# A change to a kernel

A Trainium2 kernel in raw Bass. Each change is traced through the code before it is run; then its result is given, and at the end why.

## The inputs

The reference program's inputs, by name, type and shape:

~~~text
x: float32 [32, 64, 1024]
itok_B_0_7: int32 [32]
L0_cond_W: float32 [1024, 1024]
L0_cond_Wr: float32 [8, 1024]
L0_cond_A: float32 [8, 16, 1024]
L0_cond_B: float32 [8, 1024, 16]
L0_ffn_W: float32 [1024, 1024]
L0_ffn_b: float32 [1024]
L0_ffn_A: float32 [4, 8, 1024]
L0_ffn_Bm: float32 [4, 1024, 8]
L0_ffn_Wr: float32 [4, 1024]
~~~

## The kernel

This version passes the check below. Parts that the changes do not touch are left out, as marked.

~~~python
import concourse.bass as bass
from concourse import mybir
from contextlib import ExitStack
def adaln_ffn_kernel(nc, part_2, part_1, part_3, part_4, tokens, gate_proj, mix_rows, language, out):
    F32 = mybir.dt.float32
    F32R = mybir.dt.float32r
    I32 = mybir.dt.int32
    U32 = mybir.dt.uint32
    ALU = mybir.AluOpType
    ACT = mybir.ActivationFunctionType
    AX = mybir.AxisListType
    P = 128
    BANK = 512
    D = out.shape[1]
    KC = D // P
    HALF = KC // 2
    TILES = out.shape[0] // P
    PAIRS = TILES // 2
    E1 = 8
    ER1 = gate_proj.shape[2] - E1
    R1 = ER1 // E1
    E2 = 4
    MIX = mix_rows.shape[0]
# ... lines 24 to 26 left out
    LANG_BIAS = 5.0
    WIDE = 3 * P
    HB = part_4.shape[2]
    HTAIL = HB - WIDE
    ROWS_A = HALF * P
    MCOLS = 2 * HB
    Z_SECOND = P + SMALL2
    PROJ2_AT = P
    LOGIT2_AT = P + ER2
    TAIL_M = 2 * HTAIL
    PROJ_AT = TAIL_M
    LOGIT_AT = PROJ_AT + ER1
    TAIL = TAIL_M + ER1 + E1
    CUT = (0, 2 * P, HB)
    WARM_UP = 6
    STEPS_F = 7 * HALF
    RING = 6
    Q_P2, Q_P1, Q_P5, Q_P3, Q_P6, Q_P7, Q_P4 = range(7)
    C21, C11, C12, C22 = range(4)
# ... lines 46 to 48 left out
    BANK_A, BANK_B, BANK_C, BANK_D, BANK_T, BANK_U, BANK_V = 3, 0, 1, 2, 4, 6, 7
    FIRST_BANK = (0, 0, 1, 1)
    SECOND_BANK = (2, 3, 6, 7)
    RT_BANK = 4
    ctx = ExitStack()
    with ctx:
        def sb(name, shape, dt=F32):
            return ctx.enter_context(nc.sbuf_tensor(name, shape, dt))
        def sem(name):
            return ctx.enter_context(nc.semaphore(name))
# ... lines 59 to 63 left out
        c_plain = sb("c_plain", [P, 4, HALF, HB])
# ... lines 65 to 93 left out
        with nc.sbuf_tensor("bt_high", [P, KC, P], F32R) as bt_high, \
                nc.sbuf_tensor("bt_low", [P, KC, P], F32R) as bt_low:
            pass
        stage = sb("stage", [P, 2, D])
        IN_W = ROWS_A + P + HB
        with nc.sbuf_tensor("in_1", [P, HALF, IN_W], F32) as in_1, \
                nc.sbuf_tensor("in_2", [P, HALF, IN_W], F32) as in_2, \
                nc.sbuf_tensor("in_3", [P, HALF, 2 * ROWS_A + HB], F32) as in_3, \
                nc.sbuf_tensor("in_4", [P, HALF, HB], F32) as in_4, \
                nc.sbuf_tensor("a_sum", [P, HALF, ROWS_A], F32) as a_sum, \
                nc.sbuf_tensor("a_high", [P, RING, ROWS_A], F32R) as a_high, \
                nc.sbuf_tensor("a_low", [P, RING, ROWS_A], F32R) as a_low, \
                nc.sbuf_tensor("b_high", [P, RING, HB], F32R) as b_high, \
                nc.sbuf_tensor("b_low", [P, RING, HB], F32R) as b_low:
# ... lines 108 to 112 left out
        def block_pair(n, name, highs, lows):
            highs[n] = sb(name + "_high", [P, HALF, WIDE], F32R)
            lows[n] = sb(name + "_low", [P, HALF, WIDE], F32R)
# ... lines 116 to 125 left out
        sums = ctx.enter_context(nc.psum_tensor("sums", [P, 8, BANK], F32))
# ... lines 127 to 129 left out
        a12 = in_2[:, :, 0:ROWS_A]
        a21 = in_3[:, :, 0:ROWS_A]
        a22 = in_3[:, :, ROWS_A:2 * ROWS_A]
        b11 = in_1[:, :, ROWS_A + P:IN_W]
        b21 = in_2[:, :, ROWS_A + P:IN_W]
        b12 = in_3[:, :, 2 * ROWS_A:2 * ROWS_A + HB]
        b22 = in_4[:, :, :]
        s1 = s2 = a_sum[:, :, :]
# ... lines 138 to 140 left out
        A_OF = {Q_P2: a12, Q_P1: a11, Q_P5: s1, Q_P3: s4, Q_P6: s2, Q_P7: s3, Q_P4: a22}
        B_OF = {Q_P2: b21, Q_P1: b11, Q_P5: t1, Q_P3: b22, Q_P6: t2, Q_P7: t3, Q_P4: t4}
        LOW_RANK = {Q_P2: HALF, Q_P1: 0, Q_P5: 0, Q_P3: HALF}
        low_rank_in = {Q_P2: in_2[:, :, ROWS_A:ROWS_A + P], Q_P1: in_1[:, :, ROWS_A:ROWS_A + P]}
        gate_in = c_plain[:, C12, :, :].rearrange("p k c -> p (k c)")[:, 0:KC * (ER1 + E1)]
        mix_in = c_plain[0:MIX, C12, :, :].rearrange("p k c -> p (k c)")[:, KC * (ER1 + E1):KC * (ER1 + E1) + D]
        c0_sum = c_plain[:, C22, 0, :]
        here_1 = [sem(f"here_1_{k}") for k in range(HALF)]
        here_2 = [sem(f"here_2_{k}") for k in range(HALF)]
        here_3 = [sem(f"here_3_{k}") for k in range(HALF)]
        here_4 = [sem(f"here_4_{k}") for k in range(HALF)]
        here_2_first = [sem(f"here_2_first_{i}") for i in range(3)]
        gate_here = sem("gate_here")
        mix_here = sem("mix_here")
        lang_here = sem("lang_here")
# ... lines 156 to 159 left out
        mask_made = sem("mask_made")
        mask_sign = sem("mask_sign")
        expert_made = sem("expert_made")
        first_high = sem("first_high")
        first_low = sem("first_low")
        op_high = sem("op_high")
        op_split = sem("op_split")
        f_s1 = sem("f_s1")
        f_s2 = sem("f_s2")
        f_s3 = sem("f_s3")
        f_s4 = sem("f_s4")
        f_t1 = sem("f_t1")
# ... lines 172 to 174 left out
        stepped = sem("stepped")
        upper_done = sem("upper_done")
        lower_done = sem("lower_done")
        copied_out = sem("copied_out")
# ... lines 179 to 183 left out
        c11_made = sem("c11_made")
        c22_ident = sem("c22_ident")
# ... lines 186 to 246 left out
        def as_f32(t):
            return t.bitcast(F32)
        def bank(n, a=0, b=WIDE):
            return sums[:, n, a:b]
        def both(a, b):
            return sums[:, BANK_T:BANK_T + 2, a:b]
        def z_tail(t):
            return sums[:, BANK_T + t, 0:2 * Z_SECOND].rearrange("p (a c) -> p a c", c=Z_SECOND)[:, :, 0:P]
        def z_tails():
            return both(0, 2 * Z_SECOND).rearrange("p t (a c) -> p t a c", c=Z_SECOND)[:, :, :, 0:P]
        def of_step(n):
            return n // HALF, n % HALF
        def row_sums(dt, p, a=0, b=None):
            b = CUT[p + 1] - CUT[p] if b is None else b
            if p == 0:
                return sums[:, FIRST_BANK[dt], dt % 2 * CUT[1] + a:dt % 2 * CUT[1] + b]
            return sums[:, SECOND_BANK[dt], a:b]
        def rt_sums(p, a=0, b=None):
            b = CUT[p + 1] - CUT[p] if b is None else b
            return sums[:, RT_BANK + p, a:b]
        def two_tiles(lower, p):
            if p == 0:
                return sums[:, FIRST_BANK[2 * lower], :].rearrange("p (t c) -> p t c", t=2)
            n = SECOND_BANK[2 * lower]
            return sums[:, n:n + 2, 0:HB - CUT[1]]
        def two_rows(c, lower, p):
            return c_plain[:, c, 2 * lower:2 * lower + 2, CUT[p]:CUT[p + 1]]
        def wide_of(c):
            return c_plain[:, c, :, 0:WIDE]
        def tail_of(c):
            return c_plain[:, c, :, WIDE:HB]
        def tail_part(t, c):
            h = HALF if c in (C21, C22) else 0
            a = HTAIL if c in (C12, C22) else 0
            return t[:, h:h + HALF, a:a + HTAIL]
        block = ctx.enter_context(nc.Block())
        @block.sync
        def _(sp):
            sp.dma_start(in_2[:, 0, 0:2 * P], part_2[0, :, 0:2 * P]).then_inc(here_2_first[0], 16)
            sp.dma_start(in_2[:, 0, 2 * P:ROWS_A + P], part_2[0, :, 2 * P:ROWS_A + P]).then_inc(here_2_first[2], 16)
            sp.dma_start(in_2[:, 0, ROWS_A + P + CUT[1]:IN_W], part_2[0, :, ROWS_A + P + CUT[1]:IN_W])\
                .then_inc(here_2[0], 16)
            for k in range(1, HALF):
                sp.dma_start(in_2[:, k, :], part_2[k]).then_inc(here_2[k], 16)
            for k in range(HALF):
                sp.dma_start(in_1[:, k, :], part_1[k]).then_inc(here_1[k], 16)
            for k in range(HALF):
                sp.dma_start(in_3[:, k, :], part_3[k]).then_inc(here_3[k], 16)
            for k in range(HALF):
                sp.dma_start(in_4[:, k, :], part_4[k]).then_inc(here_4[k], 16)
            sp.dma_start(gate_in, gate_proj.rearrange("p k c -> p (k c)")).then_inc(gate_here, 16)
            sp.dma_start(mix_in, mix_rows).then_inc(mix_here, 16)
            def load_token(t, odd):
                sp.dma_start(stage[:, odd, :], tokens[t]).then_inc(x_here[odd], 16)
            def load_pair(j):
                sp.wait_ge(s_made, 4 * j)
                for odd in range(2):
                    sp.wait_ge(x_split[odd], j)
                    load_token(2 * j + odd, odd)
            def store(j):
                sp.wait_ge(tails_out, j + 1)
                sp.wait_ge(a_out, j + 1)
                sp.wait_ge(c_out, j + 1)
                sp.dma_start(out[bass.ds(2 * j * P, P), :], rows[:, 0, :]).then_inc(stored[0], 16)
                sp.wait_ge(b_out, j + 1)
                sp.wait_ge(d_out, j + 1)
                sp.dma_start(out[bass.ds((2 * j + 1) * P, P), :], rows[:, 1, :]).then_inc(stored[1], 16)
            def store_last(j):
                def block_out(t, a, b):
                    return sp.dma_start(out[(2 * j + t) * P:(2 * j + t + 1) * P, a:b], rows[:, t, a:b])
                sp.wait_ge(tails_out, j + 1)
                block_out(0, 2 * WIDE, D).then_inc(stored[0], 16)
                block_out(1, 2 * WIDE, D).then_inc(stored[1], 16)
                sp.wait_ge(a_out, j + 1)
                block_out(0, 0, WIDE).then_inc(stored[0], 16)
                sp.wait_ge(d_out, j + 1)
                block_out(1, WIDE, 2 * WIDE).then_inc(stored[1], 16)
                sp.wait_ge(b_out, j + 1)
                block_out(1, 0, WIDE).then_inc(stored[1], 16)
                sp.wait_ge(c_out, j + 1)
                block_out(0, WIDE, 2 * WIDE).then_inc(stored[0], 16)
            sp.wait_ge(stepped, (Q_P3 + 1) * HALF)
            for odd in range(2):
                load_token(odd, odd)
            load_pair(1)
            with sp.Fori(0, PAIRS - 2) as j:
                load_pair(j + 2)
                store(j)
            store(PAIRS - 2)
            store_last(PAIRS - 1)
            sp.wait_ge(stored[0], 16 * (PAIRS + 2))
            sp.wait_ge(stored[1], 16 * (PAIRS + 2))
        @block.gpsimd
        def _(pool):
            nc.gpsimd.memset(ident[:, :], 0.0).then_inc(ident_zero, 1)
            pool.wait_ge(ident_zero, 1)
            nc.gpsimd.affine_select(out=ident[:, :], in_=ident[:, :], compare_op=ALU.not_equal, fill=1.0,
                                    base=0, pattern=[[-1, P]], channel_multiplier=1).then_inc(ident_made, 1)
            nc.gpsimd.iota(expert_no[:, :], pattern=[[1, E1]], base=0, channel_multiplier=0,
                           allow_small_or_imprecise_dtypes=True).then_inc(expert_made, 1)
            nc.gpsimd.memset(mix_is_low[:, :], 0.0).then_inc(mask_zero, 1)
            pool.wait_ge(mask_zero, 1)
            nc.gpsimd.memset(mix_is_low[ER2:2 * ER2, :], 1.0).then_inc(mask_zero, 1)
            pool.wait_ge(mask_zero, 2)
            nc.gpsimd.affine_select(out=mix_is_low[:, :], in_=mix_is_low[:, :], compare_op=ALU.not_equal, fill=1.0,
                                    base=-(MIX - 1), pattern=[[0, 1]], channel_multiplier=1).then_inc(mask_made, 1)
            pool.wait_ge(mask_made, 1)
            nc.gpsimd.tensor_scalar(mix_sign[:, :], mix_is_low[:, :], -2.0, 1.0, ALU.mult, ALU.add)\
                .then_inc(mask_sign, 1)
            pool.wait_ge(copied_out, 4 * (Q_P5 + 1))
            for dt, a in ((0, P), (1, 2 * P), (3, HB - P)):
                nc.gpsimd.tensor_tensor(c_plain[:, C22, dt, a:a + P], c_plain[:, C22, dt, a:a + P], ident[:, :],
                                        ALU.add).then_inc(c22_ident, 1)
            def minus(dst, a, b):
                return nc.gpsimd.tensor_tensor(dst, a, b, ALU.subtract)
            def add_s(j, first=False):
                def block_of(odd, h):
                    return stage[:, odd, h * HALF * P:(h + 1) * HALF * P]
                def s_of(n):
                    return s_plain[:, n, :, :].rearrange("p k c -> p (k c)")
                if first:
                    pool.wait_ge(op_split, STEPS_F)
                else:
                    pool.wait_ge(s_split, 4 * j)
                pool.wait_ge(x_here[0], 16 * j + 16)
                pool.wait_ge(x_here[1], 16 * j + 16)
                nc.gpsimd.tensor_tensor(s_of(S1), block_of(1, 0), block_of(1, 1), ALU.add).then_inc(s1_made, 1)
                pool.wait_ge(s1_made, j + 1)
                minus(s_of(S2), s_of(S1), block_of(0, 0)).then_inc(s_made, 1)
                minus(s_of(S3), block_of(0, 0), block_of(1, 0)).then_inc(s_made, 2)
                pool.wait_ge(s_made, 4 * j + 1)
                minus(s_of(S4), block_of(0, 1), s_of(S2)).then_inc(s_made, 1)
            add_s(0, first=True)
            with pool.Fori(1, PAIRS) as j:
                add_s(j)
        @block.scalar
        def _(act):
            act.dma_start(in_2[:, 0, ROWS_A + P:ROWS_A + P + CUT[1]], part_2[0, :, ROWS_A + P:ROWS_A + P + CUT[1]])\
                .then_inc(here_2_first[1], 16)
            act.dma_start(lang_i[:, :], language).then_inc(lang_here, 16)
            def copy(out_, in_):
                return nc.scalar.activation(out_, in_, ACT.Copy)
            act.wait_ge(here_2_first[0], 16)
            copy(a_high[:, 0, 0:2 * P], a12[:, 0, 0:2 * P])
            act.wait_ge(here_2_first[1], 16)
            copy(b_high[:, 0, 0:CUT[1]], b21[:, 0, 0:CUT[1]]).then_inc(first_high, 1)
            act.wait_ge(here_2_first[2], 16)
            copy(a_high[:, 0, 2 * P:ROWS_A], a12[:, 0, 2 * P:ROWS_A]).then_inc(first_high, 1)
            act.wait_ge(here_2[0], 16)
            copy(b_high[:, 0, CUT[1]:HB], b21[:, 0, CUT[1]:HB]).then_inc(first_high, 1)
            copy(bt_high[:, HALF, :], low_rank_in[Q_P2][:, 0, :]).then_inc(op_high, 1)
            def round_step(n):
                q, k = of_step(n)
                if n >= RING:
                    act.wait_ge(stepped, n - RING + 1)
                if q == Q_P2:
                    act.wait_ge(here_2[k], 16)
                elif q == Q_P1:
                    act.wait_ge(here_1[k], 16)
                elif q == Q_P5:
                    act.wait_ge(f_s1, k + 1)
                    act.wait_ge(f_t1, k + 1)
                elif q == Q_P3:
                    act.wait_ge(f_s4, k + 1)
                    act.wait_ge(here_4[k], 16)
                elif q == Q_P6:
                    act.wait_ge(f_s2, k + 1)
                    act.wait_ge(f_t2, k + 1)
                elif q == Q_P7:
                    act.wait_ge(f_s3, k + 1)
                    act.wait_ge(f_t3, k + 1)
                else:
                    act.wait_ge(f_t4, k + 1)
                copy(a_high[:, n % RING, :], A_OF[q][:, k, :])
                if q in (Q_P2, Q_P1):
                    copy(bt_high[:, LOW_RANK[q] + k, :], low_rank_in[q][:, k, :])
                copy(b_high[:, n % RING, :], B_OF[q][:, k, :]).then_inc(op_high, 1)
            def copy_out(q, c):
                for lower in range(2):
                    act.wait_ge(lower_done if lower else upper_done, q + 1)
                    for p in range(2):
                        copy(two_rows(c, lower, p), two_tiles(lower, p)).then_inc(copied_out, 1)
            for n in range(1, 7):
                round_step(n)
            copy_out(Q_P2, C11)
            act.wait_ge(stepped, HALF)
            for p in range(2):
                last = copy(c0_sum[:, CUT[p]:CUT[p + 1]], rt_sums(p))
            last.then_inc(rt_read, 1)
            for n in range(7, 11):
                round_step(n)
            copy_out(Q_P1, C21)
            round_step(11)
            act.wait_ge(c0_added, 2)
            copy(c0_high[:, 0:WIDE], c0_sum[:, 0:WIDE])
            copy(c0_high[:, 2 * WIDE:2 * WIDE + HTAIL], c0_sum[:, WIDE:HB]).then_inc(c0_rounded, 1)
            round_step(12)
            act.wait_ge(gate_here, 16)
            copy(ct_high[:, :, TAIL_M:TAIL], gate_in.rearrange("p (k c) -> p k c", k=KC)).then_inc(gate_high, 1)
            round_step(13)
            act.wait_ge(mix_here, 16)
            copy(mix[:, :], mix_in).then_inc(mix_high, 1)
            round_step(14)
            round_step(15)
            act.wait_ge(c0_split, 1)
            copy_out(Q_P5, C22)
# ... lines 453 to 456 left out
            copy_out(Q_P3, C12)
            act.wait_ge(stepped, (Q_P3 + 1) * HALF)
            copy(c0_high[:, WIDE:WIDE + CUT[1]], rt_sums(0))
            copy(c0_high[:, WIDE + CUT[1]:2 * WIDE], rt_sums(1, 0, WIDE - CUT[1]))
            copy(c0_high[:, 2 * WIDE + HTAIL:MCOLS], rt_sums(1, WIDE - CUT[1])).then_inc(c0_rounded, 1)
            for n in range(20, STEPS_F):
                round_step(n)
            def round_x(j, odd):
                act.wait_ge(x_here[odd], 16 * j + 16)
                copy(st_high[:, odd, :, :].rearrange("p k c -> p (k c)"), stage[:, odd, :]).then_inc(x_rounded[odd], 1)
            def round_s(j, n):
                act.wait_ge(s_made, 4 * j + n + 1)
                copy(s_high[:, n, :, :], s_plain[:, n, :, :]).then_inc(s_rounded, 1)
            def round_tail(c):
                copy(tail_part(ct_high, c), tail_of(c)).then_inc(ct_rounded, 1)
            def round_block(n, c):
                copy(cw_high[n][:, :, :], wide_of(c)).then_inc(cw_rounded, 1)
            def round_t(n, c):
                copy(t_high[n][:, :, :], wide_of(c)).then_inc(t_rounded, 1)
# ... lines 476 to 493 left out
            def pair(j, first=False, last=False):
# ... lines 495 to 530 left out
                act.wait_ge(tails_done, j + 1)
                copy(rows[:, :, 2 * WIDE:D].rearrange("p t (a c) -> p t a c", c=P), z_tails()).then_inc(tails_out, 1)
                if not last:
                    act.wait_ge(p4_done, j + 1)
                    round_x(j + 1, 1)
                act.wait_ge(a_done, j + 1)
                copy(rows[:, 0, 0:WIDE], bank(BANK_A)).then_inc(a_out, 1)
            pair(0, first=True)
            with act.Fori(1, PAIRS - 1) as j:
# ... lines 540 to 542 left out
        def _(dve):
            dve.wait_ge(ident_made, 1)
            nc.vector.tensor_copy(ident_r[:, :], ident[:, :]).then_inc(ident_rounded, 1)
            nc.vector.memset(v_rows[:, :, 3 * ER2:3 * ER2 + 2], 1.0).then_inc(ones_made, 1)
            def low_part(dst, src, high):
                return nc.vector.tensor_tensor(dst, src, as_f32(high), ALU.subtract)
            def minus(dst, a, b):
                return nc.vector.tensor_tensor(dst, a, b, ALU.subtract)
            dve.wait_ge(first_high, 1)
            low_part(a_low[:, 0, 0:2 * P], a12[:, 0, 0:2 * P], a_high[:, 0, 0:2 * P])
            low_part(b_low[:, 0, 0:CUT[1]], b21[:, 0, 0:CUT[1]], b_high[:, 0, 0:CUT[1]]).then_inc(first_low, 1)
            dve.wait_ge(first_high, 2)
            low_part(a_low[:, 0, 2 * P:ROWS_A], a12[:, 0, 2 * P:ROWS_A], a_high[:, 0, 2 * P:ROWS_A])\
                .then_inc(first_low, 1)
            dve.wait_ge(first_high, 3)
            low_part(b_low[:, 0, CUT[1]:HB], b21[:, 0, CUT[1]:HB], b_high[:, 0, CUT[1]:HB]).then_inc(first_low, 1)
            dve.wait_ge(op_high, 1)
            low_part(bt_low[:, HALF, :], low_rank_in[Q_P2][:, 0, :], bt_high[:, HALF, :]).then_inc(op_split, 1)
            def split_step(n):
                q, k = of_step(n)
                dve.wait_ge(op_high, n + 1)
                low_part(a_low[:, n % RING, :], A_OF[q][:, k, :], a_high[:, n % RING, :])
                if q in (Q_P2, Q_P1):
                    c = LOW_RANK[q] + k
                    low_part(bt_low[:, c, :], low_rank_in[q][:, k, :], bt_high[:, c, :])
                low_part(b_low[:, n % RING, :], B_OF[q][:, k, :], b_high[:, n % RING, :]).then_inc(op_split, 1)
            def make_s1_t1(k):
                dve.wait_ge(here_3[k], 16)
                nc.vector.tensor_tensor(s1[:, k, :], a21[:, k, :], a22[:, k, :], ALU.add).then_inc(f_s1, 1)
                minus(t1[:, k, :], b12[:, k, :], b11[:, k, :]).then_inc(f_t1, 1)
            def make_s2(k):
                dve.wait_ge(f_s1, k + 1)
                minus(s2[:, k, :], s1[:, k, :], a11[:, k, :]).then_inc(f_s2, 1)
            def make_s4(k):
                dve.wait_ge(f_s2, k + 1)
                minus(s4[:, k, :], a12[:, k, :], s2[:, k, :]).then_inc(f_s4, 1)
            def make_t2(k):
                dve.wait_ge(here_4[k], 16)
                dve.wait_ge(f_t1, k + 1)
                minus(t2[:, k, :], b22[:, k, :], t1[:, k, :]).then_inc(f_t2, 1)
            def make_s3_t3(k):
                minus(s3[:, k, :], a11[:, k, :], a21[:, k, :]).then_inc(f_s3, 1)
                minus(t3[:, k, :], b22[:, k, :], b12[:, k, :]).then_inc(f_t3, 1)
            def make_t4(k):
                dve.wait_ge(f_t2, k + 1)
                minus(t4[:, k, :], b21[:, k, :], t2[:, k, :]).then_inc(f_t4, 1)
            def add_out(q, c, lower, onto):
                if lower:
                    dve.wait_ge(stepped, (q + 1) * HALF)
                else:
                    dve.wait_ge(upper_done, q + 1)
                for p in range(2):
                    nc.vector.tensor_tensor(two_rows(c, lower, p), two_tiles(lower, p), two_rows(onto, lower, p),
                                            ALU.add).then_inc(added_out, 1)
            for n in range(1, 8):
                split_step(n)
            for k in range(3):
                make_s1_t1(k)
                split_step(8 + k)
            make_s1_t1(3)
            dve.wait_ge(rt_read, 1)
            dve.wait_ge(stepped, (Q_P1 + 1) * HALF)
            nc.vector.tensor_tensor(c0_sum[:, 0:CUT[1]], rt_sums(0), c0_sum[:, 0:CUT[1]], ALU.add).then_inc(c0_added, 1)
            nc.vector.tensor_tensor(c0_sum[:, CUT[1]:HB], rt_sums(1), c0_sum[:, CUT[1]:HB], ALU.add)\
                .then_inc(c0_added, 1)
            split_step(11)
            make_s2(0)
            make_s2(1)
            make_s4(0)
            dve.wait_ge(c0_rounded, 1)
            low_part(c0_low[:, 0:WIDE], c0_sum[:, 0:WIDE], c0_high[:, 0:WIDE])
            low_part(c0_low[:, 2 * WIDE:2 * WIDE + HTAIL], c0_sum[:, WIDE:HB],
                     c0_high[:, 2 * WIDE:2 * WIDE + HTAIL]).then_inc(c0_split, 1)
            split_step(12)
            make_s2(2)
            make_s4(1)
            dve.wait_ge(gate_high, 1)
            low_part(ct_low[:, :, TAIL_M:TAIL], gate_in.rearrange("p (k c) -> p k c", k=KC),
                     ct_high[:, :, TAIL_M:TAIL]).then_inc(gate_split, 1)
            split_step(13)
            make_s2(3)
            make_s4(2)
            dve.wait_ge(mix_high, 1)
            dve.wait_ge(mask_sign, 1)
            nc.vector.tensor_scalar(mix_in, mix_in, mix_is_low[0:MIX, 0:1], None, ALU.mult).then_inc(mix_masked, 1)
            split_step(14)
            make_s4(3)
            dve.wait_ge(mix_masked, 1)
            nc.vector.scalar_tensor_tensor(out=mix[:, :], in0=as_f32(mix[:, :]), scalar=mix_sign[0:MIX, 0:1],
                                           in1=mix_in, op0=ALU.mult, op1=ALU.add).then_inc(mix_split, 1)
            split_step(15)
            make_t2(0)
            split_step(16)
            dve.wait_ge(copied_out, 4 * (Q_P1 + 1))
            nc.vector.tensor_tensor(c_plain[:, C11, :, :], c_plain[:, C11, :, :], c_plain[:, C21, :, :], ALU.add)\
                .then_inc(c11_made, 1)
            make_t2(1)
            split_step(17)
            dve.wait_ge(lang_here, 16)
            dve.wait_ge(expert_made, 1)
            nc.vector.tensor_copy(lang_f[:, :], lang_i[:, :]).then_inc(vec, 1)
            make_t2(2)
            dve.wait_ge(vec, 1)
            nc.vector.tensor_tensor(lang_bias[:, :, :], lang_f[:, :].unsqueeze(2).to_broadcast([P, TILES, E1]),
                                    expert_no[:, :].unsqueeze(1).to_broadcast([P, TILES, E1]),
                                    ALU.is_equal).then_inc(vec, 1)
            make_t2(3)
            dve.wait_ge(vec, 2)
            nc.vector.tensor_scalar(lang_bias[:, :, :], lang_bias[:, :, :], LANG_BIAS, None, ALU.mult)\
                .then_inc(vec, 1)
            VEC_START = 3
            split_step(18)
            make_s3_t3(0)
            split_step(19)
            make_s3_t3(1)
            split_step(20)
            make_s3_t3(2)
            dve.wait_ge(c0_rounded, 2)
            low_part(c0_low[:, WIDE:WIDE + CUT[1]], rt_sums(0), c0_high[:, WIDE:WIDE + CUT[1]])
            low_part(c0_low[:, WIDE + CUT[1]:2 * WIDE], rt_sums(1, 0, WIDE - CUT[1]),
                     c0_high[:, WIDE + CUT[1]:2 * WIDE])
            low_part(c0_low[:, 2 * WIDE + HTAIL:MCOLS], rt_sums(1, WIDE - CUT[1]), c0_high[:, 2 * WIDE + HTAIL:MCOLS])\
                .then_inc(c0_split, 1)
            split_step(21)
            make_s3_t3(3)
            split_step(22)
            make_t4(0)
            make_t4(1)
            split_step(23)
            dve.wait_ge(copied_out, 4 * (Q_P3 + 1))
            add_out(Q_P6, C12, 0, C12)
            add_out(Q_P6, C12, 1, C12)
            split_step(24)
            make_t4(2)
            split_step(25)
            make_t4(3)
            split_step(26)
            split_step(27)
            def split_x(j, odd):
                dve.wait_ge(x_rounded[odd], j + 1)
                low_part(st_low[:, odd, :, :].rearrange("p k c -> p (k c)"), stage[:, odd, :],
                         st_high[:, odd, :, :].rearrange("p k c -> p (k c)")).then_inc(x_split[odd], 1)
            def split_s(j, n):
                dve.wait_ge(s_rounded, 4 * j + n + 1)
                low_part(s_low[:, n, :, :], s_plain[:, n, :, :], s_high[:, n, :, :]).then_inc(s_split, 1)
            TAIL_ORDER = (C11, C12, C22, C21)
            def split_tail(c):
                dve.wait_ge(ct_rounded, TAIL_ORDER.index(c) + 1)
                low_part(tail_part(ct_low, c), tail_of(c), tail_part(ct_high, c)).then_inc(ct_split, 1)
            def split_block(n, c):
                dve.wait_ge(cw_rounded, n + 1)
                low_part(cw_low[n][:, :, :], wide_of(c), cw_high[n][:, :, :]).then_inc(cw_split, 1)
            def split_t(n, c):
                dve.wait_ge(t_rounded, n + 1)
                low_part(t_low[n][:, :, :], wide_of(c), t_high[n][:, :, :]).then_inc(t_split, 1)
            split_x(0, 0)
            dve.wait_ge(c22_ident, 3)
            add_out(Q_P7, C22, 0, C22)
            split_x(0, 1)
            add_out(Q_P7, C22, 1, C22)
            split_tail(C11)
            split_tail(C12)
            split_block(B11, C11)
            minus(wide_of(C11), wide_of(C12), wide_of(C11)).then_inc(t1_made, 1)
            dve.wait_ge(added_out, 8)
            split_tail(C22)
            split_block(B22, C22)
            minus(wide_of(C12), wide_of(C22), wide_of(C12)).then_inc(t3_made, 1)
            add_out(Q_P4, C21, 0, C21)
            add_out(Q_P4, C21, 1, C21)
            split_tail(C21)
            dve.wait_ge(t1_made, 1)
            minus(wide_of(C22), wide_of(C22), wide_of(C11)).then_inc(t2_made, 1)
            split_block(B21, C21)
            split_s(0, S2)
            split_t(T2, C22)
            minus(wide_of(C21), wide_of(C21), wide_of(C22)).then_inc(t4_made, 1)
            STEPS = 14
            def pair(j, first=False, last=False):
                base = STEPS * j + VEC_START
                step = [0]
                def link(ins):
                    step[0] += 1
                    ins.then_inc(vec, 1)
                    dve.wait_ge(vec, base + step[0])
# ... lines 728 to 828 left out
        def _(pe):
            def mm(out_, lhs, rhs, start=False, stop=False):
                return nc.tensor.matmul(out_, lhs, rhs, start=start, stop=stop, skip_group_check=True)
            def pe_loop(start, end):
                return nc.Fori(start, end, engines=(mybir.EngineType.PE,), hint_back_edge=True)
            HH, HL, LH = range(3)
# ... lines 835 to 839 left out
            BEGINS = (Q_P2, Q_P1, Q_P6)
            RT_BEGINS = (Q_P2, Q_P1)
            def rows_product(n, dt, p, kind):
                q, k = of_step(n)
                lhs = (a_high, a_high, a_low)[kind]
                rhs = (b_high, b_low, b_high)[kind]
                return mm(row_sums(dt, p), lhs[:, n % RING, dt * P:(dt + 1) * P], rhs[:, n % RING, CUT[p]:CUT[p + 1]],
                          start=q in BEGINS and k == 0 and kind == HH and (p == 1 or dt % 2 == 0))
            def tiles_product(n, lower, p):
                for kind in (HH, HL, LH):
                    for dt in (2 * lower, 2 * lower + 1):
                        last = rows_product(n, dt, p, kind)
                return last
            def low_rank_product(n):
                q, k = of_step(n)
                for p in range(2):
                    for kind in (HH, HL, LH):
                        lhs = (bt_high, bt_high, bt_low)[kind]
                        rhs = (b_high, b_low, b_high)[kind]
                        last = mm(rt_sums(p), lhs[:, LOW_RANK[q] + k, :], rhs[:, n % RING, CUT[p]:CUT[p + 1]],
                                  start=q in RT_BEGINS and k == 0 and kind == HH)
                return last
            def one(dt, p, a):
                return mm(row_sums(dt, p, a, a + P), ident_r[:, :], ident_r[:, :])
            pe.wait_ge(first_high, 1)
            for dt in range(2):
                rows_product(0, dt, 0, HH)
            pe.wait_ge(first_low, 1)
            for kind in (HL, LH):
                for dt in range(2):
                    rows_product(0, dt, 0, kind)
            pe.wait_ge(first_low, 2)
            tiles_product(0, 1, 0)
            pe.wait_ge(first_low, 3)
            tiles_product(0, 0, 1)
            tiles_product(0, 1, 1)
            pe.wait_ge(op_split, 1)
            low_rank_product(0).then_inc(stepped, 1)
            for n in range(1, STEPS_F):
                q, k = of_step(n)
                pe.wait_ge(op_split, n + 1)
                for lower in range(2):
                    for p in range(2):
                        if k == 0 and q in (Q_P1, Q_P5, Q_P3, Q_P6):
                            pe.wait_ge(copied_out, 4 * (q - 1) + 2 * lower + p + 1)
                        if k == 0 and q in (Q_P7, Q_P4):
                            pe.wait_ge(added_out, 4 * (q - Q_P7) + 2 * lower + p + 1)
                        last = tiles_product(n, lower, p)
                    if k == HALF - 1:
# ... lines 889 to 909 left out
            def tail(odd, chunks):
                for k in chunks:
                    for kind in (HH, HL, LH):
                        lhs = (st_high, st_high, st_low)[kind]
                        rhs = (ct_high, ct_low, ct_high)[kind]
                        last = mm(bank(BANK_T + odd, 0, TAIL), lhs[:, odd, k, :], rhs[:, k, :],
                                  start=k == 0 and kind == HH, stop=k == KC - 1 and kind == LH)
                return last
# ... lines 918 to 925 left out
            def of_x(n, odd, h, b_high, b_low, fresh):
                return wide(n, st_high, st_low, (odd, h * HALF), b_high, b_low, fresh)
            def of_s(n, s, b_high, b_low, fresh):
                return wide(n, s_high, s_low, (s, 0), b_high, b_low, fresh)
            def lora(n, t, a, b, fresh=False):
                for i, (lhs, rhs) in enumerate(((ut_high, c0_high), (ut_high, c0_low), (ut_low, c0_high))):
                    last = mm(bank(n, 0, b - a), lhs[:, t, :], rhs[:, a:b], start=fresh and i == 0)
                return last
            def mixed(n, t, a, b):
                return mm(bank(n, 0, b - a), vt[:, t, :], mix[:, a:b])
# ... lines 936 to 1014 left out
def kernel(**inputs):
# ... lines 1016 to 1018 left out
    P = 128
    x = np.asarray(inputs["x"])
    batch, seq, D = x.shape
    KC = D // P
    H = D // 2
    tokens = batch * seq
    tiles = tokens // P
    W, Wr, A, B = (np.asarray(inputs["L0_cond_" + n]) for n in ("W", "Wr", "A", "B"))
# ... lines 1027 to 1030 left out
    half_1 = np.concatenate([z[:, :3 * P], tail[:, :cut]], axis=1)
    half_2 = np.concatenate([z[:, 3 * P:6 * P], tail[:, cut:]], axis=1)
    b_t = B.transpose(1, 0, 2).reshape(D, -1)
    def chunks(*parts):
        return np.concatenate(parts, axis=1).reshape(H // P, P, -1)
    part_1 = chunks(W[:H, :H], b_t[:H], half_1[:H])
    part_2 = chunks(W[H:, :H], b_t[H:], half_1[H:])
    part_3 = chunks(W[:H, H:], W[H:, H:], half_2[:H])
    part_4 = chunks(half_2[H:])
    x_t = x.reshape(tiles, P, KC, P).transpose(0, 3, 2, 1).reshape(tiles, P, D)
    gate_proj = np.concatenate([A.reshape(-1, D), Wr], axis=0).T.reshape(KC, P, -1).transpose(1, 0, 2)
# ... lines 1042 to 1048 left out
    args = [nc.dram_tensor(n, a.shape, mybir.dt.from_np(a.dtype), kind="ExternalInput").ap()
            for n, a in arrays.items()]
    out = nc.dram_tensor("out", (tokens, D), mybir.dt.float32, kind="ExternalOutput").ap()
# ... lines 1052 to 1055 left out
~~~

## The check

Each version is built for the chip and then run in the instruction-level simulator with its race detector on. The run must end, and the outputs must be finite and agree with the reference within bounds. A version can fail by a data race, a semaphore race, a deadlock, NaN or inf, wrong values, a read of memory that it has not written, or a refusal by the build. The simulator fills memory that was never written with NaN and refuses most reads of bytes that still belong to an earlier tile.

## Change 1, to the kernel above

~~~diff
--- before.py
+++ after.py
@@ -130,8 +130,8 @@
         a12 = in_2[:, :, 0:ROWS_A]
         a21 = in_3[:, :, 0:ROWS_A]
         a22 = in_3[:, :, ROWS_A:2 * ROWS_A]
-        b11 = in_1[:, :, ROWS_A + P:IN_W]
-        b21 = in_2[:, :, ROWS_A + P:IN_W]
+        b11 = in_1[:, :, ROWS_A:ROWS_A + HB]
+        b21 = in_2[:, :, ROWS_A:ROWS_A + HB]
         b12 = in_3[:, :, 2 * ROWS_A:2 * ROWS_A + HB]
         b22 = in_4[:, :, :]
         s1 = s2 = a_sum[:, :, :]
@@ -141,7 +141,7 @@
         A_OF = {Q_P2: a12, Q_P1: a11, Q_P5: s1, Q_P3: s4, Q_P6: s2, Q_P7: s3, Q_P4: a22}
         B_OF = {Q_P2: b21, Q_P1: b11, Q_P5: t1, Q_P3: b22, Q_P6: t2, Q_P7: t3, Q_P4: t4}
         LOW_RANK = {Q_P2: HALF, Q_P1: 0, Q_P5: 0, Q_P3: HALF}
-        low_rank_in = {Q_P2: in_2[:, :, ROWS_A:ROWS_A + P], Q_P1: in_1[:, :, ROWS_A:ROWS_A + P]}
+        low_rank_in = {Q_P2: in_2[:, :, ROWS_A + HB:IN_W], Q_P1: in_1[:, :, ROWS_A + HB:IN_W]}
         gate_in = c_plain[:, C12, :, :].rearrange("p k c -> p (k c)")[:, 0:KC * (ER1 + E1)]
         mix_in = c_plain[0:MIX, C12, :, :].rearrange("p k c -> p (k c)")[:, KC * (ER1 + E1):KC * (ER1 + E1) + D]
         c0_sum = c_plain[:, C22, 0, :]
@@ -149,7 +149,7 @@
         here_2 = [sem(f"here_2_{k}") for k in range(HALF)]
         here_3 = [sem(f"here_3_{k}") for k in range(HALF)]
         here_4 = [sem(f"here_4_{k}") for k in range(HALF)]
-        here_2_first = [sem(f"here_2_first_{i}") for i in range(3)]
+        here_2_first = [sem(f"here_2_first_{i}") for i in range(2)]
         gate_here = sem("gate_here")
         mix_here = sem("mix_here")
         lang_here = sem("lang_here")
@@ -160,9 +160,13 @@
         mask_made = sem("mask_made")
         mask_sign = sem("mask_sign")
         expert_made = sem("expert_made")
-        first_high = sem("first_high")
-        first_low = sem("first_low")
-        op_high = sem("op_high")
+        first_a_high = sem("first_a_high")
+        first_b_high = sem("first_b_high")
+        first_b_rest = sem("first_b_rest")
+        first_a_low = sem("first_a_low")
+        first_b_low = sem("first_b_low")
+        op_a_high = sem("op_a_high")
+        op_b_high = sem("op_b_high")
         op_split = sem("op_split")
         f_s1 = sem("f_s1")
         f_s2 = sem("f_s2")
@@ -254,6 +258,9 @@
             return sums[:, BANK_T + t, 0:2 * Z_SECOND].rearrange("p (a c) -> p a c", c=Z_SECOND)[:, :, 0:P]
         def z_tails():
             return both(0, 2 * Z_SECOND).rearrange("p t (a c) -> p t a c", c=Z_SECOND)[:, :, :, 0:P]
+        def row_tile(dt):
+            at = (dt + 2) % HALF * P
+            return slice(at, at + P)
         def of_step(n):
             return n // HALF, n % HALF
         def row_sums(dt, p, a=0, b=None):
@@ -282,10 +289,11 @@
         block = ctx.enter_context(nc.Block())
         @block.sync
         def _(sp):
-            sp.dma_start(in_2[:, 0, 0:2 * P], part_2[0, :, 0:2 * P]).then_inc(here_2_first[0], 16)
-            sp.dma_start(in_2[:, 0, 2 * P:ROWS_A + P], part_2[0, :, 2 * P:ROWS_A + P]).then_inc(here_2_first[2], 16)
-            sp.dma_start(in_2[:, 0, ROWS_A + P + CUT[1]:IN_W], part_2[0, :, ROWS_A + P + CUT[1]:IN_W])\
-                .then_inc(here_2[0], 16)
+            sp.dma_start(in_2[:, 0, 2 * P:ROWS_A + CUT[1]], part_2[0, :, 2 * P:ROWS_A + CUT[1]])\
+                .then_inc(here_2_first[0], 16)
+            sp.dma_start(in_2[:, 0, ROWS_A + CUT[1]:IN_W], part_2[0, :, ROWS_A + CUT[1]:IN_W])\
+                .then_inc(here_2_first[1], 16)
+            sp.dma_start(in_2[:, 0, 0:2 * P], part_2[0, :, 0:2 * P]).then_inc(here_2[0], 16)
             for k in range(1, HALF):
                 sp.dma_start(in_2[:, k, :], part_2[k]).then_inc(here_2[k], 16)
             for k in range(HALF):
@@ -381,20 +389,16 @@
                 add_s(j)
         @block.scalar
         def _(act):
-            act.dma_start(in_2[:, 0, ROWS_A + P:ROWS_A + P + CUT[1]], part_2[0, :, ROWS_A + P:ROWS_A + P + CUT[1]])\
-                .then_inc(here_2_first[1], 16)
             act.dma_start(lang_i[:, :], language).then_inc(lang_here, 16)
             def copy(out_, in_):
                 return nc.scalar.activation(out_, in_, ACT.Copy)
             act.wait_ge(here_2_first[0], 16)
-            copy(a_high[:, 0, 0:2 * P], a12[:, 0, 0:2 * P])
+            copy(a_high[:, 0, 2 * P:ROWS_A], a12[:, 0, 2 * P:ROWS_A]).then_inc(first_a_high, 1)
             act.wait_ge(here_2_first[1], 16)
-            copy(b_high[:, 0, 0:CUT[1]], b21[:, 0, 0:CUT[1]]).then_inc(first_high, 1)
-            act.wait_ge(here_2_first[2], 16)
-            copy(a_high[:, 0, 2 * P:ROWS_A], a12[:, 0, 2 * P:ROWS_A]).then_inc(first_high, 1)
+            copy(b_high[:, 0, CUT[1]:HB], b21[:, 0, CUT[1]:HB]).then_inc(first_b_rest, 1)
+            copy(bt_high[:, HALF, :], low_rank_in[Q_P2][:, 0, :])
             act.wait_ge(here_2[0], 16)
-            copy(b_high[:, 0, CUT[1]:HB], b21[:, 0, CUT[1]:HB]).then_inc(first_high, 1)
-            copy(bt_high[:, HALF, :], low_rank_in[Q_P2][:, 0, :]).then_inc(op_high, 1)
+            copy(a_high[:, 0, 0:2 * P], a12[:, 0, 0:2 * P]).then_inc(first_a_high, 1)
             def round_step(n):
                 q, k = of_step(n)
                 if n >= RING:
@@ -417,36 +421,36 @@
                     act.wait_ge(f_t3, k + 1)
                 else:
                     act.wait_ge(f_t4, k + 1)
-                copy(a_high[:, n % RING, :], A_OF[q][:, k, :])
+                ins = copy(a_high[:, n % RING, :], A_OF[q][:, k, :])
                 if q in (Q_P2, Q_P1):
-                    copy(bt_high[:, LOW_RANK[q] + k, :], low_rank_in[q][:, k, :])
-                copy(b_high[:, n % RING, :], B_OF[q][:, k, :]).then_inc(op_high, 1)
+                    ins = copy(bt_high[:, LOW_RANK[q] + k, :], low_rank_in[q][:, k, :])
+                ins.then_inc(op_a_high, 1)
+                copy(b_high[:, n % RING, :], B_OF[q][:, k, :]).then_inc(op_b_high, 1)
             def copy_out(q, c):
                 for lower in range(2):
                     act.wait_ge(lower_done if lower else upper_done, q + 1)
                     for p in range(2):
                         copy(two_rows(c, lower, p), two_tiles(lower, p)).then_inc(copied_out, 1)
-            for n in range(1, 7):
+            for n in range(1, 8):
                 round_step(n)
             copy_out(Q_P2, C11)
             act.wait_ge(stepped, HALF)
             for p in range(2):
                 last = copy(c0_sum[:, CUT[p]:CUT[p + 1]], rt_sums(p))
             last.then_inc(rt_read, 1)
-            for n in range(7, 11):
+            for n in range(8, 12):
                 round_step(n)
             copy_out(Q_P1, C21)
-            round_step(11)
             act.wait_ge(c0_added, 2)
             copy(c0_high[:, 0:WIDE], c0_sum[:, 0:WIDE])
             copy(c0_high[:, 2 * WIDE:2 * WIDE + HTAIL], c0_sum[:, WIDE:HB]).then_inc(c0_rounded, 1)
             round_step(12)
+            round_step(13)
             act.wait_ge(gate_here, 16)
             copy(ct_high[:, :, TAIL_M:TAIL], gate_in.rearrange("p (k c) -> p k c", k=KC)).then_inc(gate_high, 1)
-            round_step(13)
+            round_step(14)
             act.wait_ge(mix_here, 16)
             copy(mix[:, :], mix_in).then_inc(mix_high, 1)
-            round_step(14)
             round_step(15)
             act.wait_ge(c0_split, 1)
             copy_out(Q_P5, C22)
@@ -548,23 +552,26 @@
                 return nc.vector.tensor_tensor(dst, src, as_f32(high), ALU.subtract)
             def minus(dst, a, b):
                 return nc.vector.tensor_tensor(dst, a, b, ALU.subtract)
-            dve.wait_ge(first_high, 1)
-            low_part(a_low[:, 0, 0:2 * P], a12[:, 0, 0:2 * P], a_high[:, 0, 0:2 * P])
-            low_part(b_low[:, 0, 0:CUT[1]], b21[:, 0, 0:CUT[1]], b_high[:, 0, 0:CUT[1]]).then_inc(first_low, 1)
-            dve.wait_ge(first_high, 2)
+            dve.wait_ge(here_2_first[0], 16)
+            nc.vector.tensor_copy(b_high[:, 0, 0:CUT[1]], b21[:, 0, 0:CUT[1]]).then_inc(first_b_high, 1)
+            dve.wait_ge(first_a_high, 1)
             low_part(a_low[:, 0, 2 * P:ROWS_A], a12[:, 0, 2 * P:ROWS_A], a_high[:, 0, 2 * P:ROWS_A])\
-                .then_inc(first_low, 1)
-            dve.wait_ge(first_high, 3)
-            low_part(b_low[:, 0, CUT[1]:HB], b21[:, 0, CUT[1]:HB], b_high[:, 0, CUT[1]:HB]).then_inc(first_low, 1)
-            dve.wait_ge(op_high, 1)
+                .then_inc(first_a_low, 1)
+            dve.wait_ge(first_b_high, 1)
+            low_part(b_low[:, 0, 0:CUT[1]], b21[:, 0, 0:CUT[1]], b_high[:, 0, 0:CUT[1]]).then_inc(first_b_low, 1)
+            dve.wait_ge(first_b_rest, 1)
+            low_part(b_low[:, 0, CUT[1]:HB], b21[:, 0, CUT[1]:HB], b_high[:, 0, CUT[1]:HB]).then_inc(first_b_low, 1)
+            dve.wait_ge(first_a_high, 2)
+            low_part(a_low[:, 0, 0:2 * P], a12[:, 0, 0:2 * P], a_high[:, 0, 0:2 * P]).then_inc(first_a_low, 1)
             low_part(bt_low[:, HALF, :], low_rank_in[Q_P2][:, 0, :], bt_high[:, HALF, :]).then_inc(op_split, 1)
             def split_step(n):
                 q, k = of_step(n)
-                dve.wait_ge(op_high, n + 1)
+                dve.wait_ge(op_a_high, n)
                 low_part(a_low[:, n % RING, :], A_OF[q][:, k, :], a_high[:, n % RING, :])
                 if q in (Q_P2, Q_P1):
                     c = LOW_RANK[q] + k
                     low_part(bt_low[:, c, :], low_rank_in[q][:, k, :], bt_high[:, c, :])
+                dve.wait_ge(op_b_high, n)
                 low_part(b_low[:, n % RING, :], B_OF[q][:, k, :], b_high[:, n % RING, :]).then_inc(op_split, 1)
             def make_s1_t1(k):
                 dve.wait_ge(here_3[k], 16)
@@ -580,8 +587,12 @@
                 dve.wait_ge(here_4[k], 16)
                 dve.wait_ge(f_t1, k + 1)
                 minus(t2[:, k, :], b22[:, k, :], t1[:, k, :]).then_inc(f_t2, 1)
-            def make_s3_t3(k):
+            def make_s3(k):
+                dve.wait_ge(f_s1, k + 1)
                 minus(s3[:, k, :], a11[:, k, :], a21[:, k, :]).then_inc(f_s3, 1)
+            def make_t3(k):
+                dve.wait_ge(here_4[k], 16)
+                dve.wait_ge(f_t1, k + 1)
                 minus(t3[:, k, :], b22[:, k, :], b12[:, k, :]).then_inc(f_t3, 1)
             def make_t4(k):
                 dve.wait_ge(f_t2, k + 1)
@@ -596,87 +607,85 @@
                                             ALU.add).then_inc(added_out, 1)
             for n in range(1, 8):
                 split_step(n)
+            make_s1_t1(0)
+            make_s1_t1(1)
+            split_step(8)
+            make_s1_t1(2)
+            split_step(9)
+            make_s1_t1(3)
+            split_step(10)
             for k in range(3):
-                make_s1_t1(k)
-                split_step(8 + k)
-            make_s1_t1(3)
+                make_s2(k)
+            make_s4(0)
+            split_step(11)
+            make_s2(3)
+            for k in range(1, HALF):
+                make_s4(k)
+            make_t2(0)
             dve.wait_ge(rt_read, 1)
             dve.wait_ge(stepped, (Q_P1 + 1) * HALF)
             nc.vector.tensor_tensor(c0_sum[:, 0:CUT[1]], rt_sums(0), c0_sum[:, 0:CUT[1]], ALU.add).then_inc(c0_added, 1)
             nc.vector.tensor_tensor(c0_sum[:, CUT[1]:HB], rt_sums(1), c0_sum[:, CUT[1]:HB], ALU.add)\
                 .then_inc(c0_added, 1)
-            split_step(11)
-            make_s2(0)
-            make_s2(1)
-            make_s4(0)
+            make_t2(1)
             dve.wait_ge(c0_rounded, 1)
             low_part(c0_low[:, 0:WIDE], c0_sum[:, 0:WIDE], c0_high[:, 0:WIDE])
             low_part(c0_low[:, 2 * WIDE:2 * WIDE + HTAIL], c0_sum[:, WIDE:HB],
                      c0_high[:, 2 * WIDE:2 * WIDE + HTAIL]).then_inc(c0_split, 1)
             split_step(12)
-            make_s2(2)
-            make_s4(1)
+            make_t2(2)
+            make_t2(3)
+            split_step(13)
+            for k in range(HALF):
+                make_s3(k)
             dve.wait_ge(gate_high, 1)
             low_part(ct_low[:, :, TAIL_M:TAIL], gate_in.rearrange("p (k c) -> p k c", k=KC),
                      ct_high[:, :, TAIL_M:TAIL]).then_inc(gate_split, 1)
-            split_step(13)
-            make_s2(3)
-            make_s4(2)
+            split_step(14)
+            dve.wait_ge(copied_out, 4 * (Q_P1 + 1))
+            nc.vector.tensor_tensor(c_plain[:, C11, :, :], c_plain[:, C11, :, :], c_plain[:, C21, :, :], ALU.add)\
+                .then_inc(c11_made, 1)
             dve.wait_ge(mix_high, 1)
             dve.wait_ge(mask_sign, 1)
             nc.vector.tensor_scalar(mix_in, mix_in, mix_is_low[0:MIX, 0:1], None, ALU.mult).then_inc(mix_masked, 1)
-            split_step(14)
-            make_s4(3)
             dve.wait_ge(mix_masked, 1)
             nc.vector.scalar_tensor_tensor(out=mix[:, :], in0=as_f32(mix[:, :]), scalar=mix_sign[0:MIX, 0:1],
                                            in1=mix_in, op0=ALU.mult, op1=ALU.add).then_inc(mix_split, 1)
             split_step(15)
-            make_t2(0)
-            split_step(16)
-            dve.wait_ge(copied_out, 4 * (Q_P1 + 1))
-            nc.vector.tensor_tensor(c_plain[:, C11, :, :], c_plain[:, C11, :, :], c_plain[:, C21, :, :], ALU.add)\
-                .then_inc(c11_made, 1)
-            make_t2(1)
-            split_step(17)
+            for k in range(HALF):
+                make_t3(k)
             dve.wait_ge(lang_here, 16)
             dve.wait_ge(expert_made, 1)
             nc.vector.tensor_copy(lang_f[:, :], lang_i[:, :]).then_inc(vec, 1)
-            make_t2(2)
             dve.wait_ge(vec, 1)
             nc.vector.tensor_tensor(lang_bias[:, :, :], lang_f[:, :].unsqueeze(2).to_broadcast([P, TILES, E1]),
                                     expert_no[:, :].unsqueeze(1).to_broadcast([P, TILES, E1]),
                                     ALU.is_equal).then_inc(vec, 1)
-            make_t2(3)
             dve.wait_ge(vec, 2)
             nc.vector.tensor_scalar(lang_bias[:, :, :], lang_bias[:, :, :], LANG_BIAS, None, ALU.mult)\
                 .then_inc(vec, 1)
             VEC_START = 3
-            split_step(18)
-            make_s3_t3(0)
-            split_step(19)
-            make_s3_t3(1)
-            split_step(20)
-            make_s3_t3(2)
+            split_step(16)
+            for k in range(HALF):
+                make_t4(k)
+            for n in range(17, 20):
+                split_step(n)
             dve.wait_ge(c0_rounded, 2)
             low_part(c0_low[:, WIDE:WIDE + CUT[1]], rt_sums(0), c0_high[:, WIDE:WIDE + CUT[1]])
             low_part(c0_low[:, WIDE + CUT[1]:2 * WIDE], rt_sums(1, 0, WIDE - CUT[1]),
                      c0_high[:, WIDE + CUT[1]:2 * WIDE])
             low_part(c0_low[:, 2 * WIDE + HTAIL:MCOLS], rt_sums(1, WIDE - CUT[1]), c0_high[:, 2 * WIDE + HTAIL:MCOLS])\
                 .then_inc(c0_split, 1)
-            split_step(21)
-            make_s3_t3(3)
-            split_step(22)
-            make_t4(0)
-            make_t4(1)
-            split_step(23)
+            for n in range(20, 23):
+                split_step(n)
             dve.wait_ge(copied_out, 4 * (Q_P3 + 1))
             add_out(Q_P6, C12, 0, C12)
             add_out(Q_P6, C12, 1, C12)
-            split_step(24)
-            make_t4(2)
-            split_step(25)
-            make_t4(3)
-            split_step(26)
+            for n in range(23, 27):
+                split_step(n)
+            dve.wait_ge(c22_ident, 3)
+            add_out(Q_P7, C22, 0, C22)
+            add_out(Q_P7, C22, 1, C22)
             split_step(27)
             def split_x(j, odd):
                 dve.wait_ge(x_rounded[odd], j + 1)
@@ -696,10 +705,7 @@
                 dve.wait_ge(t_rounded, n + 1)
                 low_part(t_low[n][:, :, :], wide_of(c), t_high[n][:, :, :]).then_inc(t_split, 1)
             split_x(0, 0)
-            dve.wait_ge(c22_ident, 3)
-            add_out(Q_P7, C22, 0, C22)
             split_x(0, 1)
-            add_out(Q_P7, C22, 1, C22)
             split_tail(C11)
             split_tail(C12)
             split_block(B11, C11)
@@ -843,7 +849,7 @@
                 q, k = of_step(n)
                 lhs = (a_high, a_high, a_low)[kind]
                 rhs = (b_high, b_low, b_high)[kind]
-                return mm(row_sums(dt, p), lhs[:, n % RING, dt * P:(dt + 1) * P], rhs[:, n % RING, CUT[p]:CUT[p + 1]],
+                return mm(row_sums(dt, p), lhs[:, n % RING, row_tile(dt)], rhs[:, n % RING, CUT[p]:CUT[p + 1]],
                           start=q in BEGINS and k == 0 and kind == HH and (p == 1 or dt % 2 == 0))
             def tiles_product(n, lower, p):
                 for kind in (HH, HL, LH):
@@ -861,21 +867,32 @@
                 return last
             def one(dt, p, a):
                 return mm(row_sums(dt, p, a, a + P), ident_r[:, :], ident_r[:, :])
-            pe.wait_ge(first_high, 1)
+            pe.wait_ge(first_a_high, 1)
+            pe.wait_ge(first_b_high, 1)
             for dt in range(2):
                 rows_product(0, dt, 0, HH)
-            pe.wait_ge(first_low, 1)
-            for kind in (HL, LH):
-                for dt in range(2):
-                    rows_product(0, dt, 0, kind)
-            pe.wait_ge(first_low, 2)
+            pe.wait_ge(first_a_low, 1)
+            for dt in range(2):
+                rows_product(0, dt, 0, LH)
+            pe.wait_ge(first_b_low, 1)
+            for dt in range(2):
+                rows_product(0, dt, 0, HL)
+            pe.wait_ge(first_b_low, 2)
+            tiles_product(0, 0, 1)
+            pe.wait_ge(first_a_low, 2)
             tiles_product(0, 1, 0)
-            pe.wait_ge(first_low, 3)
-            tiles_product(0, 0, 1)
             tiles_product(0, 1, 1)
             pe.wait_ge(op_split, 1)
             low_rank_product(0).then_inc(stepped, 1)
-            for n in range(1, STEPS_F):
+            pe.wait_ge(op_b_high, 1)
+            for kind in (HH, HL, LH):
+                if kind == HL:
+                    pe.wait_ge(op_split, 2)
+                for p in range(2):
+                    for dt in range(HALF):
+                        rows_product(1, dt, p, kind)
+            low_rank_product(1).then_inc(stepped, 1)
+            for n in range(2, STEPS_F):
                 q, k = of_step(n)
                 pe.wait_ge(op_split, n + 1)
                 for lower in range(2):
@@ -1033,9 +1050,11 @@
     b_t = B.transpose(1, 0, 2).reshape(D, -1)
     def chunks(*parts):
         return np.concatenate(parts, axis=1).reshape(H // P, P, -1)
-    part_1 = chunks(W[:H, :H], b_t[:H], half_1[:H])
-    part_2 = chunks(W[H:, :H], b_t[H:], half_1[H:])
-    part_3 = chunks(W[:H, H:], W[H:, H:], half_2[:H])
+    def turned(block):
+        return np.roll(block, 2 * P, axis=1)
+    part_1 = chunks(turned(W[:H, :H]), half_1[:H], b_t[:H])
+    part_2 = chunks(turned(W[H:, :H]), half_1[H:], b_t[H:])
+    part_3 = chunks(turned(W[:H, H:]), turned(W[H:, H:]), half_2[:H])
     part_4 = chunks(half_2[H:])
     x_t = x.reshape(tiles, P, KC, P).transpose(0, 3, 2, 1).reshape(tiles, P, D)
     gate_proj = np.concatenate([A.reshape(-1, D), Wr], axis=0).T.reshape(KC, P, -1).transpose(1, 0, 2)
~~~

### Trace

1. The diff in order.
 - `b11`, `b21`, `low_rank_in`: b columns now at ROWS_A, low-rank columns at ROWS_A+HB up to IN_W.
 - Semaphores: `here_2_first` goes from 3 to 2; `first_high`, `first_low`, `op_high` go, and seven names come.
 - `row_tile(dt)`: lhs column slice.
 - SP: three DMAs for chunk 0 of `in_2`; the ACT one goes.
 - ACT: new step 0, split `op_a_high`/`op_b_high`, round_step(7) and round_step(11) moved earlier, gate and mix copies moved.
 - DVE: copies part of `b_high`; makers and add_outs are reordered.
 - PE: new step 0 order, step 1 unrolled, loop starts at 2.
 - Host: `turned` blocks, new concatenation order.

2. Layout. The indexing implies HALF=4 and ROWS_A=4P. `np.roll(block, 2*P, axis=1)` puts old columns 0:2P at 2P:4P. `row_tile`: dt 0→2P, 1→3P, 2→0, 3→P, so logical tile dt meets its own columns. All four A blocks (a11, a12, a21, a22) are turned, so sums such as `s1` stay aligned; half_2 is not an lhs and is not turned. `one(dt, ...)` and Pool's `C22` identity add use logical output rows. Does the low-rank slice match? The parts are (W, half, b_t), widths 4P, HB, P, and IN_W = ROWS_A+P+HB: it matches.

3. Chunk 0 DMAs: 2P:ROWS_A+CUT[1], ROWS_A+CUT[1]:IN_W, 0:2P. Together they cover the row once. ACT waits for `here_2_first[0]` before a12[2P:], `[1]` before b21's rest and the low-rank part, and `here_2[0]` before a12[0:2P]. DVE waits for `here_2_first[0]` before b21[0:CUT[1]], which lies inside the first DMA. Each read is covered.

4. DVE step 0. `tensor_copy(b_high...)` writes an F32R tile, as DVE does for `ident_r`. Its own later read is behind `dve.wait_ge(first_b_high, 1)`, which a same-engine read-after-write needs, since the Trainium skill says DRAIN does not make it safe. `a_high` halves sit behind `first_a_high` 1 and 2. `bt_high` has no increment of its own; the following ACT copy raises `first_a_high` to 2, and ScalarE is a strict FIFO, the same one-increment-after-two-copies form used in every round_step. Each semaphore has one incrementing engine, so no wait can be met by a rival increment.

5. PE step 0. HH for dt 0,1 needs a_high[2P:4P] and b_high[0:CUT[1]]: `first_a_high` 1, `first_b_high` 1. dt 0 starts bank 0; dt 1 writes columns 256 up with no start and finds clear bits, so overwrites. LH needs a_low: `first_a_low` 1. HL needs b_low: `first_b_low` 1. `tiles_product(0,0,1)` needs the b rest, high and low: `first_b_low` 2 follows `first_b_rest`. It starts banks 2 and 3. dt 2,3 wait for `first_a_low` 2, start banks 1, 6 and 7. The low-rank product waits for `op_split` 1. Start flags: one per bank before any accumulation there, complete.

6. PE step 1. `op_b_high` 1 follows ACT's a, bt and b copies of step 1. HH uses only high parts; HL waits for `op_split` 2, which also covers LH and bt_low. k=1, so no start. Count of `stepped`: 1 after step 0, 2 after step 1, then the loop. No bank wait existed for q=0. For n=1 neither the copied_out nor the HALF-1 branch applies.

7. Counters. Step 0 no longer raises `op_*_high`; step n leaves them at n, and `split_step` waits for n: n=1→1, n=14→14, n=27→27. Ring reuse: round_step(6) overwrites slot 0 after `stepped` 1; PE's step 0 had waited on every DVE low part, so DVE's reads and its b_high write are ordered before it. split_step(n) writes a_low only after `op_a_high`, whose ACT copy came after `stepped` n-5.

8. In-place sums. `s1 = s2 = a_sum`: make_s2(k) destroys s1[k], needed by round and split of step 8+k. make_s2(0..2) come after split_step(10), make_s2(3) after split_step(11); those splits waited for ACT's copies. f_s1 and f_s2 waits cover read-after-write. If t2 reuses t1's bytes, make_t2 starts after split_step(11), which closes that too. s4 comes before P3's rounds.

9. Is make_t4 too early? It now follows split_step(16), while t2[1..3] are still wanted by steps 17 to 19. Were t4 placed on t2's bytes this would corrupt P6. The lines giving s3, s4, t1 to t4 are left out. On b21, whose printed other uses are in P2 (steps 0-3), it is free. Similarly make_s3 runs after split_step(13), after every make_s2 has read a11; make_t3 after split_step(15), after b22's last P3 read. The old combined maker's new separate forms wait on f_s1, and on here_4 with f_t1. No printed line shows a clash.

10. Deadlock, early part. ACT rounds 1..7: n=7 needs `stepped` 2. copy_out(Q_P2) needs PE steps to 3, splits 1..3 given. Round 8 needs f_s1 1, round 9 f_s1 2: both before split_step(8). Round 10 needs 3, before split_step(9); round 11 needs 4 and `stepped` 6, made before split_step(10). PE step 4 waits for copied_out 1..4, already issued ahead of round 8. DVE then needs `stepped` 8; splits to 11 are done. ACT waits for `c0_added` 2 after copy_out(Q_P1), and DVE's adds need only PE and `rt_read`. No ring of waits.

11. Middle. Rounds 12 and 13 need f_s4 1, 2 and here_4: all four s4 are ready. gate_high follows round 13 on ACT; DVE waits for it after split_step(13). mix_high follows round 14, awaited after split_step(14). c11 needs copied_out 8, issued before round 12. copy_out(Q_P5) needs c0_split 1, made before split_step(12). `mix_masked` still guards the second mix operation.

12. Late. DVE waits for c0_rounded 2 after split_step(19): ACT needs `stepped` 16, supplied. add_out(Q_P6) before split 23 needs upper_done 5 and `stepped` 20: splits to 19 exist. add_out(Q_P7) before split 27 needs `stepped` 24, splits to 23 exist, and c22_ident 3 needs copied_out 12. PE step 24 waits for added_out 5..8, now given sooner. The order of adds remains P6, P7, P4, so the thresholds hold. Bank reads follow upper_done or `stepped` as formerly.

13. Net semaphores: +3. Tile sizes are unchanged. The riskiest access is make_t4 after split_step(16), whose destination line is unseen; among printed ones it is make_s2 over s1, closed by splits 10 and 11. Every printed count and layout agrees, so the forecast is a pass.

Verdict before the run: it passes the check (chance of passing: 87 in 100).

### Result

The version passed the check.

## Why change 1 passed

A near version failed with a semaphore race:

~~~text
SemaphoreRace: Activation (I-215) increments semaphore 129:first_b_high from 1 to 2 and is not ordered after DVE (I-535)'s wait for it >= 1, which can be met by DVE (I-531) (incremented it to 1) and also by this update: on hardware the wait may pass after either.
~~~

From that version to this one:

~~~diff
--- before.py
+++ after.py
@@ -163,4 +163,5 @@
         first_a_high = sem("first_a_high")
         first_b_high = sem("first_b_high")
+        first_b_rest = sem("first_b_rest")
         first_a_low = sem("first_a_low")
         first_b_low = sem("first_b_low")
@@ -395,5 +396,5 @@
             copy(a_high[:, 0, 2 * P:ROWS_A], a12[:, 0, 2 * P:ROWS_A]).then_inc(first_a_high, 1)
             act.wait_ge(here_2_first[1], 16)
-            copy(b_high[:, 0, CUT[1]:HB], b21[:, 0, CUT[1]:HB]).then_inc(first_b_high, 1)
+            copy(b_high[:, 0, CUT[1]:HB], b21[:, 0, CUT[1]:HB]).then_inc(first_b_rest, 1)
             copy(bt_high[:, HALF, :], low_rank_in[Q_P2][:, 0, :])
             act.wait_ge(here_2[0], 16)
@@ -559,5 +560,5 @@
             dve.wait_ge(first_b_high, 1)
             low_part(b_low[:, 0, 0:CUT[1]], b21[:, 0, 0:CUT[1]], b_high[:, 0, 0:CUT[1]]).then_inc(first_b_low, 1)
-            dve.wait_ge(first_b_high, 2)
+            dve.wait_ge(first_b_rest, 1)
             low_part(b_low[:, 0, CUT[1]:HB], b21[:, 0, CUT[1]:HB], b_high[:, 0, CUT[1]:HB]).then_inc(first_b_low, 1)
             dve.wait_ge(first_a_high, 2)
~~~

The riskiest spot is step 0, where `b_high[:, 0, :]` now has two writers. DVE writes columns 0:CUT[1] with `nc.vector.tensor_copy(...)`, which raises `first_b_high`. ACT writes CUT[1]:HB and raises `first_b_rest`. The two copies wait on different DMAs, `here_2_first[0]` and `here_2_first[1]`, and nothing orders them against each other.

In the near version ACT's copy raised `first_b_high` too. The message names that update, from 1 to 2, against DVE's wait for 1: either copy could meet it. DVE's wait could then pass without showing that its own `tensor_copy` into `b_high` had landed. PE's `pe.wait_ge(first_b_high, 1)` likely had the same weakness, though the message names only DVE's wait. The rule, from the message, is that a wait must not be satisfiable by an update that it did not count and that is ordered neither after the wait nor after the increments that the wait counted.

Here `first_b_high` counts DVE alone and `first_b_rest` counts ACT alone, so each value names one copy. PE's later product over the rest needs no wait of its own on ACT: `pe.wait_ge(first_b_low, 2)` follows DVE's `dve.wait_ge(first_b_rest, 1)`.

The in-place sums hold too. `s1 = s2 = a_sum`, and `make_s2(0..2)` follow `split_step(10)` and `make_s2(3)` follows `split_step(11)`, after the last readers of s1. The turned weight blocks match `row_tile`: 2P, 3P, 0, P.

The trace in hindsight. The forecast was right. Step 4 decided it: "Each semaphore has one incrementing engine, so no wait can be met by a rival increment" is the very property that the near version lacked. Step 5 adds the chain through `first_b_low` 2. Recounted: net semaphores 7 - 3 - 1 = +3; `stepped` 16, 20 and 24 for the late waits; `first_b_low` 1, then 2. One aside in step 4 is false: after the change only the rounds of Q_P2 and Q_P1 raise one increment after two copies (`a_high`, then `bt_high`), while every other `round_step` raises `op_a_high` on the `a_high` copy alone. The verdict does not rest on it, since ScalarE runs its copies in order. Step 9 rested on left-out lines for where s3, s4 and t1 to t4 lie, above all t4; the pass settles for the simulator that `make_t4` after `split_step(16)` overwrites nothing still needed. Step 8's remark on t2 over t1 was conditional for the same reason. The chip itself was not run.

To carry over. When part of a buffer's fill moves to a second engine, check that each semaphore announcing the fill is raised by one engine's compute instructions only, or that any increment a wait does not count is ordered after that wait or after the increments that it counted, before trusting any wait on a low count.
